# A change to a kernel

A Trainium2 kernel in raw Bass for eight cores. Each change is traced through the code before it is run; then its result is given, and at the end why.

## The reference

~~~python
import numpy as np
import jax
import jax.numpy as jnp
def _softmax(x, axis=-1):
    return jax.nn.softmax(x, axis=axis)
def _gelu(x):
    return jax.nn.gelu(x, approximate=True)
def _silu(x):
    return jax.nn.silu(x)
def _sigmoid(x):
    return jax.nn.sigmoid(x)
def _layernorm(x, axis=-1, eps=1e-5):
    m = jnp.mean(x, axis=axis, keepdims=True)
    v = jnp.var(x, axis=axis, keepdims=True)
    return (x - m) / jnp.sqrt(v + eps)
def _scatter_add(tgt, idx, src, axis=0):
    return tgt.at[idx].add(src)
def _segment_sum(src, seg, n):
    return jax.ops.segment_sum(src, seg, n)
kernel_name = 'mk_prb_d1_jaxref_1024_5067e7'
def setup_inputs(seed: int = 0):
    np.random.seed(seed)
    _w = jnp.asarray
    def _L0_attn_setup():
        import jax, jax.numpy as jnp
        import numpy as np
        B, S, D = (4, 2048, 1024)
        H, K = (16, 64)
        EPS = 0.001
        key = jax.random.key(seed)
        ks = jax.random.split(key, 11)
        s = 0.02
        return {'x': jax.random.normal(ks[0], (B, S, D), jnp.float32), 'Wq': jax.random.normal(ks[1], (D, H, K), jnp.float32) * s, 'bq': jnp.zeros((H, K), jnp.float32), 'Wk': jax.random.normal(ks[2], (D, H, K), jnp.float32) * s, 'bk': jnp.zeros((H, K), jnp.float32), 'Wv': jax.random.normal(ks[3], (D, H, K), jnp.float32) * s, 'bv': jnp.zeros((H, K), jnp.float32), 'Wo': jax.random.normal(ks[4], (H, K, D), jnp.float32) * s, 'bo': jnp.zeros((D,), jnp.float32), 'gamma': jnp.ones((D,), jnp.float32), 'beta': jnp.zeros((D,), jnp.float32)}
    _L0_attn_in = _L0_attn_setup()
    def _L0_ffn_setup():
        import jax, jax.numpy as jnp
        import numpy as np
        FF_DIM = 2048
        TOP_K = 2
        key = jax.random.key(seed)
        k1, k2, k3, k4 = jax.random.split(key, 4)
        B, S, D, E, F = (2, 2048, 1024, 8, FF_DIM)
        std = 0.006
        return {'x': jax.random.normal(k1, (B, S, D), dtype=jnp.float32), 'gate_w': jax.random.normal(k2, (D, E), dtype=jnp.float32) * 0.02, 'gate_up_w': jax.random.normal(k3, (E, D, 2 * F), dtype=jnp.float32) * std, 'down_w': jax.random.normal(k4, (E, F, D), dtype=jnp.float32) * std}
    _L0_ffn_in = _L0_ffn_setup()
    _d = {
        "L0_attn_x": _L0_attn_in["x"],
        "L0_attn_Wq": _L0_attn_in["Wq"],
        "L0_attn_bq": _L0_attn_in["bq"],
        "L0_attn_Wk": _L0_attn_in["Wk"],
        "L0_attn_bk": _L0_attn_in["bk"],
        "L0_attn_Wv": _L0_attn_in["Wv"],
        "L0_attn_bv": _L0_attn_in["bv"],
        "L0_attn_Wo": _L0_attn_in["Wo"],
        "L0_attn_bo": _L0_attn_in["bo"],
        "L0_attn_gamma": _L0_attn_in["gamma"],
        "L0_attn_beta": _L0_attn_in["beta"],
        "L0_ffn_gate_w": _L0_ffn_in["gate_w"],
        "L0_ffn_gate_up_w": _L0_ffn_in["gate_up_w"],
        "L0_ffn_down_w": _L0_ffn_in["down_w"],
    }
    _x0 = _d["L0_attn_x"]
    _d["L0_attn_x"] = jax.random.normal(jax.random.fold_in(jax.random.key(seed), 1), (2, 8192, 1024), dtype=_x0.dtype)
    del _x0
    return _d
def reference(L0_attn_x, L0_attn_Wq, L0_attn_bq, L0_attn_Wk, L0_attn_bk, L0_attn_Wv, L0_attn_bv, L0_attn_Wo, L0_attn_bo, L0_attn_gamma, L0_attn_beta, L0_ffn_gate_w, L0_ffn_gate_up_w, L0_ffn_down_w):
    def _L0_attn_ref(x, Wq, bq, Wk, bk, Wv, bv, Wo, bo, gamma, beta):
        import jax, jax.numpy as jnp
        import numpy as np
        B, S, D = (4, 2048, 1024)
        H, K = (16, 64)
        EPS = 0.001
        q = jnp.einsum('bsd,dhk->bshk', x, Wq) + bq
        k = jnp.einsum('bsd,dhk->bshk', x, Wk) + bk
        v = jnp.einsum('bsd,dhk->bshk', x, Wv) + bv
        scale = 1.0 / jnp.sqrt(jnp.asarray(K, x.dtype))
        scores = jnp.einsum('bqhk,bshk->bhqs', q, k) * scale
        attn = jax.nn.softmax(scores, axis=-1)
        ctx = jnp.einsum('bhqs,bshk->bqhk', attn, v)
        attn_out = jnp.einsum('bqhk,hkd->bqd', ctx, Wo) + bo
        y = x + attn_out
        mu = jnp.mean(y, axis=-1, keepdims=True)
        var = jnp.mean(jnp.square(y - mu), axis=-1, keepdims=True)
        return (y - mu) * jax.lax.rsqrt(var + EPS) * gamma + beta
    def _L0_ffn_ref(x, gate_w, gate_up_w, down_w):
        import jax, jax.numpy as jnp
        import numpy as np
        FF_DIM = 2048
        TOP_K = 2
        B, S, D = x.shape
        E = gate_up_w.shape[0]
        F = down_w.shape[1]
        x_flat = x.reshape(B * S, D)
        router_logits = x_flat @ gate_w
        router_probs = jax.nn.softmax(router_logits, axis=-1)
        top_k_probs, top_k_idx = jax.lax.top_k(router_probs, TOP_K)
        top_k_probs = top_k_probs / jnp.sum(top_k_probs, axis=-1, keepdims=True)
        gate_up = jnp.einsum('nd,edh->enh', x_flat, gate_up_w)
        gate_out = gate_up[..., :F]
        up_out = gate_up[..., F:]
        hidden = jax.nn.silu(gate_out) * up_out
        expert_out = jnp.einsum('enf,efd->end', hidden, down_w)
        out_t = jnp.transpose(expert_out, (1, 0, 2))
        sel = jnp.take_along_axis(out_t, top_k_idx[:, :, None], axis=1)
        output = jnp.sum(sel * top_k_probs[:, :, None], axis=1)
        return output.reshape(B, S, D)
    x = L0_attn_x
    xn = _layernorm(x, axis=-1)
    x = x + _L0_attn_ref(xn, L0_attn_Wq, L0_attn_bq, L0_attn_Wk, L0_attn_bk, L0_attn_Wv, L0_attn_bv, L0_attn_Wo, L0_attn_bo, L0_attn_gamma, L0_attn_beta) + _L0_ffn_ref(xn, L0_ffn_gate_w, L0_ffn_gate_up_w, L0_ffn_down_w)
    return x
~~~

## The kernel

This version passes the check below. Parts that the changes do not touch are left out, as marked.

~~~python
import numpy as np
from contextlib import ExitStack
import concourse.bass as bass
import concourse.mybir as mybir
from concourse.bass_utils import run_bass_kernel_spmd
F32 = mybir.dt.float32
BF16 = mybir.dt.bfloat16
I32 = mybir.dt.int32
U8 = mybir.dt.uint8
AF = mybir.ActivationFunctionType
ALU = mybir.AluOpType
AX = mybir.AxisListType
D = 1024
DC = 8
EXPERTS = 8
FF = 2048
FC = 16
EXP_BIAS = -20.0
S = 8192
Q = 2048
NT = S // 128
TQ = Q // 128
NCH = S // 512
OCH = Q // 512
NP = 8
NQB = Q // 512
KC = S // 128
STEPS = NQB * KC
NSTEP = NP * STEPS
BT = 256
NBK = (2 * Q + EXPERTS * (BT - 1)) // BT
NJ = Q // BT
NPIECE = 12
NRING = 12
PAST_END = 65536.0
PAST_ROW = 65536.0
NPC = 12 * EXPERTS
RC_J, RC_B, RC_P = 0, EXPERTS * NJ, EXPERTS * NJ + NBK * EXPERTS
RC_I = RC_P + NPIECE
RC_T = RC_I + EXPERTS
RC_N = RC_T + TQ
N_RO = 41
def expert_steps():
    st = []
    for b in range(NBK):
        st.append(("gu", b, 0))
        if b:
            st.append(("dn", b - 1, 0))
        st += [("gu", b, u) for u in range(1, 8)]
    return st + [("dn", NBK - 1, 0)]
def weight_pieces():
    out = []
    for kind, b, u in expert_steps():
        out += [(b, u)] if kind == "gu" else [(b, 8 + j) for j in range(4)]
    return out
def side_work():
    units = []
    for c in range(NCH):
        v = [("v", c, (j, h)) for j in range(4) for h in range(2)]
# ... lines 60 to 64 left out
    at, done = [], 0
    for g in range(STEPS):
        n = (g + 1) * len(units) // STEPS
        at.append(units[done:n])
        done = n
    return at
SIDE = side_work()
def gen_a(m, q):
    p, c = m // NCH, m % NCH
    if p == 0:
        return c
    return NCH + (NCH + OCH) * (p - 1) + (2 * c + q if c < OCH else OCH + c)
def chunk_loads(m):
    first = NCH + (m - NCH) % 3
    return (m - first) // 3 + 1
def build_program():
    nc = bass.Bass("TRN2", target_bir_lowering=False)
    d_x = nc.dram_tensor("x", [S, D], F32, kind="ExternalInput").ap()
    d_wq = nc.dram_tensor("wq", [NP, 128, D], F32, kind="ExternalInput").ap()
    d_wk = nc.dram_tensor("wk", [NP, 128, D], F32, kind="ExternalInput").ap()
    d_wv = nc.dram_tensor("wv", [NP, 128, D], F32, kind="ExternalInput").ap()
    d_wo = nc.dram_tensor("wo", [128, DC * D], F32, kind="ExternalInput").ap()
    d_bqr = nc.dram_tensor("bq_r", [128, NP], F32, kind="ExternalInput").ap()
    d_bkr = nc.dram_tensor("bk_r", [128, NP], F32, kind="ExternalInput").ap()
    d_bvr = nc.dram_tensor("bv_r", [NP, 128, 128], F32, kind="ExternalInput").ap()
    d_bo = nc.dram_tensor("bo", [1, D], F32, kind="ExternalInput").ap()
    d_gw = nc.dram_tensor("gatew_r", [128, DC * EXPERTS], F32, kind="ExternalInput").ap()
    d_gam = nc.dram_tensor("gamma_rep", [128, D], F32, kind="ExternalInput").ap()
    d_bet = nc.dram_tensor("beta_rep", [128, D], F32, kind="ExternalInput").ap()
    d_gup = nc.dram_tensor("gate_up", [EXPERTS, 128, 32, DC * 128], F32, kind="ExternalInput").ap()
    d_dwn = nc.dram_tensor("down", [EXPERTS, 128, FC * D], F32, kind="ExternalInput").ap()
    d_tri = nc.dram_tensor("tri", [128, 256], F32, kind="ExternalInput").ap()
    d_rc = nc.dram_tensor("rconst", [128, RC_N], F32, kind="ExternalInput").ap()
    d_idn = nc.dram_tensor("ident", [128, 128], F32, kind="ExternalInput").ap()
    d_one = nc.dram_tensor("ones", [1, 128], F32, kind="ExternalInput").ap()
    d_xnT = nc.dram_tensor("xnT", [NCH, 128, DC * 512], BF16, kind="Internal").ap()
    d_wsc = nc.dram_tensor("wsc", [EXPERTS * 128 * NPIECE, 4 * D], BF16, kind="Internal").ap()
    d_xno = nc.dram_tensor("xno", [Q, D], BF16, kind="Internal").ap()
    d_xs = nc.dram_tensor("xs", [NBK * BT, D], BF16, kind="Internal").ap()
    d_slot = nc.dram_tensor("slot", [NBK * BT, 2], F32, kind="Internal").ap()
    d_out = nc.dram_tensor("out", [Q, D], F32, kind="ExternalOutput").ap()
    with ExitStack() as ctx:
        en = ctx.enter_context
        def sb(name, n, dt, parts=128):
            return en(nc.sbuf_tensor(name, [parts, n], dt))
        idn = sb("idn", 128, BF16)
        gwb = sb("gwb", DC * EXPERTS, BF16)
        bqr = sb("bqr", NP, F32)
        bkr = sb("bkr", NP, F32)
        bvr = sb("bvr", 2 * 128, F32)
        bob = sb("bob", D, BF16, parts=1)
        onesb = sb("onesb", 128, BF16, parts=1)
        constv = sb("constv", 2, F32)
        stats = sb("stats", 2 * 12, F32)
        mv = sb("mv", 2 * NT, F32)
        lnt = sb("lnt", NT, F32)
        rstd = sb("rstd", NT, F32)
        nmr = sb("nmr", NT, F32)
        mv2 = sb("mv2", 4, F32)
# ... lines 124 to 127 left out
        idxb = sb("idxb", TQ, I32)
        widx = sb("widx", NBK * NPIECE, I32)
        slots = sb("slots", 4 * NBK, F32)
        slot_row = sb("slot_row", 2 * NBK, I32)
        arena = en(nc.sbuf_tensor("arena", [128, 196928], U8))
        abase = nc.lookup_mls(arena).memorylocations[0].addr
        def at(name, n, dt, off):
            return nc.alloc_sbuf_tensor_at(name, [128, n], dt, offset=abase + off)
        kt = [at("kt0", S, BF16, 82240), at("kt1", S, BF16, 0)]
        vx = [at("vx0", KC * 130, BF16, 98624), at("vx1", KC * 130, BF16, 16384)]
        qt_ = [at("qt0", Q, BF16, 115264), at("qt1", Q, BF16, 33024)]
        pt = at("pt", 4 * 1024, BF16, 37120)
        cx = at("cx", 2 * 520, F32, 45312)
        ctxb = at("ctxb", TQ * D, BF16, 49472)
        wqkv = at("wqkv", 2 * 3 * D, BF16, 119360)
        xnT = at("xnTs", 3 * DC * 512, BF16, 131648)
        xst = at("xst", 12 * D, F32, 0)
        xnb = at("xnb", 3 * D, BF16, 156224)
        ro = 180544
        lgm = at("lgm", TQ * EXPERTS, F32, ro)
        el = at("el", TQ * EXPERTS, F32, ro + 512)
        sel = at("sel", TQ * EXPERTS, F32, ro + 1024)
        rest = at("rest", TQ * EXPERTS, F32, ro + 1536)
        mask = at("mask", TQ * EXPERTS, F32, ro + 2048)
        routw = at("routw", TQ * EXPERTS, F32, ro + 2560)
        maskb = at("maskb", TQ * EXPERTS, BF16, ro + 3072)
        rank = at("rank", TQ * EXPERTS, F32, ro + 3584)
        cnt = at("cnt", TQ * EXPERTS, F32, ro + 4096)
        sumA = at("sumA", TQ * EXPERTS, F32, ro + 4608)
        sumB = at("sumB", TQ * EXPERTS, F32, ro + 5120)
        posm = at("posm", TQ * EXPERTS, F32, ro + 5632)
        prod = at("prod", TQ * EXPERTS, F32, ro + 6144)
        nblk = at("nblk", EXPERTS, F32, ro + 6656)
        bendA = at("bendA", EXPERTS, F32, ro + 6688)
        bendB = at("bendB", EXPERTS, F32, ro + 6720)
        boff = at("boff", EXPERTS, F32, ro + 6752)
        pmax = at("pmax", TQ, F32, ro + 6784)
        psm = at("psm", TQ, F32, ro + 6848)
        eb = at("eb", NBK, F32, ro + 6912)
        same = at("same", NBK, F32, ro + 7008)
        ebs = at("ebs", NBK, F32, ro + 7104)
        cmpj = at("cmpj", EXPERTS * NJ, F32, ro + 9856)
        cmpb = at("cmpb", NBK * EXPERTS, F32, ro + 7424)
        tri = at("tri_s", 256, BF16, ro + 8192)
        rcon = at("rcon", RC_N, F32, ro + 8704)
        chosen = at("chosen", 4 * TQ, F32, 172608)[:].rearrange("p (k t o) -> p k t o", k=2, t=TQ)
        zero = at("zero", D, BF16, ro + 10240)
        xown = at("xown", 2 * D, BF16, ro + 12288)
        wob = at("wob", DC * D, BF16, 180544)
        yf = at("yf", 2 * D, F32, 0)
        outst = at("outst", 2 * D, F32, 8192)
        xre = at("xre", 2 * D, F32, 16384)
        gamr = at("gamr", D, F32, 24576)
        betr = at("betr", D, F32, 28672)
        ctxt = at("ctxt", 2 * D, BF16, 32768)
        xtb = at("xtb", 3 * DC * BT, BF16, 36864)
        hidb = at("hidb", 2 * FC * BT, BF16, 49472)
        silb = at("silb", 2 * 512, F32, 65856)
        yst = at("yst", 2 * D, F32, 69952)
        ring = at("ring", NRING * 4 * D, BF16, 82240)
        slots3 = slots[:].rearrange("p (b o) -> p b o", o=2)
        psA = en(nc.psum_tensor("psA", [128, 2048], F32))
        psB = en(nc.psum_tensor("psB", [128, 1024], F32))
        psK = en(nc.psum_tensor("psK", [128, 512], F32))
        psV = en(nc.psum_tensor("psV", [128, 512], F32))
        def sem(name):
            return en(nc.semaphore(name))
        d_pre = sem("d_pre")
        d_w0 = [sem("d_w0_%d" % i) for i in range(2)]
        d_wo_ = sem("d_wo")
        d_xl = [sem("d_xl%d" % i) for i in range(12)]
        d_st = [sem("d_st%d" % i) for i in range(3)]
        d_xt = [sem("d_xt%d" % i) for i in range(3)]
        d_xn = sem("d_xn")
        d_z = sem("d_z")
        d_xo = [sem("d_xo%d" % i) for i in range(2)]
        d_sx = [sem("d_sx%d" % i) for i in range(2)]
        d_pc = [sem("d_pc%d" % i) for i in range(4)]
        d_o = [sem("d_o%d" % i) for i in range(2)]
        d_ow = [sem("d_ow%d" % i) for i in range(2)]
        d_xb = [sem("d_xb%d" % i) for i in range(3)]
        d_w = [sem("d_w%d" % i) for i in range(NRING)]
        d_yw = [sem("d_yw%d" % i) for i in range(2)]
        d_si = sem("d_si")
        d_sw = sem("d_sw")
        d_sl = sem("d_sl")
        t_tr = sem("t_tr")
        t_k = sem("t_k")
        t_v = sem("t_v")
        t_q = sem("t_q")
        t_lg = sem("t_lg")
        t_cn = sem("t_cn")
        t_s = sem("t_s")
        t_pv = sem("t_pv")
        t_ct = sem("t_ct")
        t_wo = sem("t_wo")
        t_gu = sem("t_gu")
# ... lines 225 to 237 left out
        g_xb = sem("g_xb")
        v_cst = sem("v_cst")
        v_bn = sem("v_bn")
        v_ag = sem("v_ag")
# ... lines 242 to 247 left out
        v_ro = sem("v_ro")
# ... lines 249 to 261 left out
        def xslot(n):
            return xst[:, (n % 12) * D:(n % 12 + 1) * D]
        def xn_tile(n):
            return ctxb[:, n * D:(n + 1) * D] if n < TQ else xnb[:, (n % 3) * D:(n % 3 + 1) * D]
        def chunk(m):
            return xnT[:, (m % 3) * DC * 512:(m % 3 + 1) * DC * 512]
        def chunk3(m):
            return chunk(m).rearrange("p (c n) -> p c n", c=DC)
        def weights(p, which):
            o = ((p % 2) * 3 + which) * D
            return wqkv[:, o:o + D]
        def v_chunk(p, c):
            return vx[p % 2][:].rearrange("p (k h o) -> p k h o", k=KC, h=2)[:, 4 * c:4 * c + 4, :, 0:64]
        def wo_out(t, half):
            if t % 2 == 0:
                return psB[:, half * 512:(half + 1) * 512]
            return (psK if half == 0 else psV)[:]
        def prog_sync(E):
            def load_tile(n):
                if n >= 12:
                    E.wait_ge(a_nm, n - 11)
                E.dma_start(out=xslot(n), in_=d_x[n * 128:(n + 1) * 128, :]).then_inc(d_xl[n % 12], 16)
            def store_chunk(c):
                E.wait_ge(a_ev, 4 * c + 4)
                E.dma_start(out=d_xnT[c], in_=chunk(c)).then_inc(d_st[c % 3], 16)
            for n in range(16):
                load_tile(n)
            for c in range(NCH):
                store_chunk(c)
                for n in range(16 + 4 * c, min(20 + 4 * c, NT)):
                    load_tile(n)
            for m in range(NCH, NP * NCH):
                c = m % NCH
                if m < 2 * NCH:
                    E.wait_ge(d_st[c % 3], 16 * (c // 3 + 1))
                if m - 3 < NCH:
                    E.wait_ge(d_st[m % 3], 16 * ((m - 3) // 3 + 1))
                    if m - 3 < OCH:
                        E.wait_ge(t_q, m - 2)
                E.wait_ge(t_k, gen_a(m - 3, 1 if (m - 3) % NCH < OCH and m - 3 >= NCH else 0) + 1)
                E.wait_ge(t_v, m - 2)
                E.dma_start(out=chunk(m), in_=d_xnT[c]).then_inc(d_xt[m % 3], 16)
            E.wait_ge(t_pv, NSTEP)
            E.wait_ge(v_ct, NP * NQB)
            for t in range(2):
                E.dma_start(out=xre[:, t * D:(t + 1) * D], in_=d_x[t * 128:(t + 1) * 128, :]).then_inc(d_o[t], 16)
            for i in range(2):
                E.wait_ge(d_sx[i], 16 * TQ)
            for t in range(2, TQ):
                E.wait_ge(a_xf, t - 1)
# ... lines 312 to 314 left out
            def load_block(b):
                E.dma_start_transpose(
                    out=xtb[:, (b % 3) * DC * BT:(b % 3 + 1) * DC * BT].rearrange("p (c n) -> p c n", c=DC),
                    in_=d_xs[b * BT:(b + 1) * BT, :]).then_inc(d_xb[b % 3], 16)
            for b in range(NBK):
                if b >= 3:
                    E.wait_ge(t_gu, 8 * (b - 2))
                load_block(b)
            for i in range(2):
                E.wait_ge(d_yw[i], 16 * NBK)
        def prog_gpsimd(E):
            def load_weights(p):
                for i, src in enumerate((d_wq, d_wk, d_wv)):
                    E.dma_start(out=weights(p, i), in_=src[p]).then_inc(d_w0[p % 2], 16)
                E.dma_start(out=bvr[:, (p % 2) * 128:(p % 2 + 1) * 128], in_=d_bvr[p]).then_inc(d_w0[p % 2], 16)
            E.dma_start(out=idn[:], in_=d_idn).then_inc(d_pre, 16)
            E.dma_start(out=bqr[:], in_=d_bqr).then_inc(d_pre, 16)
            E.dma_start(out=bkr[:], in_=d_bkr).then_inc(d_pre, 16)
            E.dma_start(out=gwb[:], in_=d_gw).then_inc(d_pre, 16)
            load_weights(0)
            E.dma_start(out=bob[:], in_=d_bo).then_inc(d_pre, 16)
            E.dma_start(out=onesb[:], in_=d_one).then_inc(d_pre, 16)
            E.dma_start(out=tri[:], in_=d_tri).then_inc(d_pre, 16)
            E.dma_start(out=rcon[:], in_=d_rc).then_inc(d_pre, 16)
            load_weights(1)
            E.wait_ge(a_nm, TQ)
            E.dma_start(out=d_xno.rearrange("(t p) d -> p t d", p=128),
                        in_=ctxb[:].rearrange("p (t d) -> p t d", t=TQ)).then_inc(d_xn, 16)
            E.wait_ge(v_cst, 2)
            E.wait_ge(t_s, 1)
            E.dma_start(out=d_xs.rearrange("(p n) d -> p n d", p=128),
                        in_=zero[:].unsqueeze(1).to_broadcast([128, NBK * BT // 128, D])).then_inc(d_z, 16)
            E.wait_ge(v_ro, N_RO)
            E.wait_ge(d_xn, 16)
            E.wait_ge(d_z, 16)
            for t in range(TQ):
                xo = xown[:, (t % 2) * D:(t % 2 + 1) * D]
                if t >= 2:
                    E.wait_ge(d_sx[t % 2], 32 * (t // 2))
                E.dma_start(out=xo, in_=d_xno[t * 128:(t + 1) * 128, :]).then_inc(d_xo[t % 2], 16)
                E.wait_ge(d_xo[t % 2], 16 * (t // 2 + 1))
                for idx in (idxa, idxb):
                    E.indirect_dma_start(
                        out=d_xs, out_offset=bass.IndirectOffsetOnAxis(ap=idx[:, t:t + 1], axis=0),
                        in_=xo, in_offset=None).then_inc(d_sx[t % 2], 16)
            E.wait_ge(v_tk, 3)
            E.dma_start(out=d_slot.rearrange("(p n) o -> p (n o)", p=128), in_=slots[:]).then_inc(d_si, 16)
            E.wait_ge(d_si, 16)
            for t in range(TQ):
                for k, idx in enumerate((idxa, idxb)):
                    E.indirect_dma_start(
                        out=d_slot, out_offset=bass.IndirectOffsetOnAxis(ap=idx[:, t:t + 1], axis=0),
                        in_=chosen[:, k, t, :], in_offset=None).then_inc(d_sw, 16)
            E.wait_ge(d_sw, 16 * 2 * TQ)
            E.dma_start(out=slots3, in_=d_slot.rearrange("(b p) o -> p b o", p=128)).then_inc(d_sl, 16)
            k = 0
            for p in range(NP - 1):
                if p + 2 < NP:
                    E.wait_ge(t_k, gen_a(NCH * p + NCH - 1, 0) + 1)
                    E.wait_ge(t_v, NCH * (p + 1))
                    E.wait_ge(v_v, NCH * (p + 1))
                    if p == 0:
                        E.wait_ge(t_q, OCH)
                    load_weights(p + 2)
                while k * (NP - 1) < NPC * (p + 1):
                    E.wait_ge(t_s, k * (NP - 1) * STEPS // NPC + 1)
                    e, sub = k // NPIECE, k % NPIECE
                    if sub < 8:
                        src = d_gup[e, :, 4 * sub:4 * sub + 4, :].rearrange("p c n -> p (c n)")
                    else:
                        src = d_dwn[e][:, (sub - 8) * 4 * D:(sub - 7) * 4 * D]
                    if k >= 4:
                        E.wait_ge(d_pc[k % 4], 16 * (k // 4))
                    E.dma_start(out=d_wsc.rearrange("(e p s) n -> e p s n", e=EXPERTS, p=128)[e, :, sub, :],
                                in_=src).then_inc(d_pc[k % 4], 16)
                    k += 1
            for i in range(2):
                E.wait_ge(d_sx[i], 16 * TQ)
            E.dma_start(out=wob[:], in_=d_wo).then_inc(d_wo_, 16)
            pieces = weight_pieces()
            last_row = E.to_reg(EXPERTS * 128 * NPIECE - 1)
            def load_piece(i):
                b, pc = pieces[i]
                if i >= NRING:
                    ob, op = pieces[i - NRING]
                    if op < 8:
                        E.wait_ge(t_gu, 8 * ob + op + 1)
                    else:
                        E.wait_ge(t_dp, 4 * ob + op - 8 + 1)
                sl = i % NRING
                E.indirect_dma_start(
                    out=ring[:, sl * 4 * D:(sl + 1) * 4 * D], out_offset=None, in_=d_wsc,
                    in_offset=bass.IndirectOffsetOnAxis(ap=widx[:, b * NPIECE + pc:b * NPIECE + pc + 1], axis=0),
                    bounds_check=last_row, oob_is_err=False).then_inc(d_w[sl], 16)
            for i in range(4):
                E.wait_ge(d_pc[i], 16 * NPC // 4)
            E.wait_ge(t_pv, (NP - 1) * STEPS)
            E.wait_ge(t_k, gen_a(NP * NCH - 1, 0) + 1)
            E.wait_ge(t_v, NP * NCH)
            for i in range(NRING):
                load_piece(i)
# ... lines 416 to 419 left out
            def add_beta(t):
                E.wait_ge(d_o[t % 2], 16 * (t // 2 + 1))
                if t >= 2:
                    E.wait_ge(d_ow[t % 2], 16 * (t // 2))
                E.tensor_tensor(out=outst[:, (t % 2) * D:(t % 2 + 1) * D], in0=xre[:, (t % 2) * D:(t % 2 + 1) * D],
                                in1=betr[:], op=ALU.add).then_inc(g_xb, 1)
# ... lines 426 to 434 left out
            def add_block(b):
                E.wait_ge(v_y0, b + 1)
                E.wait_ge(a_y, b + 1)
                for i in range(2):
                    if b:
                        E.wait_ge(d_yw[i], 16 * b)
                for i in range(2):
                    E.indirect_dma_start(
                        out=d_out, out_offset=bass.IndirectOffsetOnAxis(ap=slot_row[:, 2 * b + i:2 * b + i + 1], axis=0),
                        in_=yst[:, i * D:(i + 1) * D], in_offset=None, compute_op=ALU.add,
                        bounds_check=last_token, oob_is_err=False).then_inc(d_yw[i], 16)
            E.wait_ge(v_sr, 1)
            for i in range(2):
                E.wait_ge(d_ow[i], 16 * TQ // 2)
            for i in range(NRING, len(pieces)):
                b, pc = pieces[i]
                if pc == 4 and b >= 2:
                    add_block(b - 2)
                load_piece(i)
            add_block(NBK - 2)
            add_block(NBK - 1)
        def prog_tensor(E):
            def transpose_tile(n):
                E.wait_ge(a_nm, n + 1)
                if n >= 2:
                    E.wait_ge(a_ev, n - 1)
                o = (n % 2) * 1024
                for c in range(DC):
                    mm = E.matmul(psA[:, o + c * 128:o + (c + 1) * 128], xn_tile(n)[:, c * 128:(c + 1) * 128], idn[:],
                                  start=(c % 4 == 0), stop=(c % 4 == 3))
                mm.then_inc(t_tr, 1)
            def k_part(p, m, c):
                return E.matmul(psK[:], weights(p, 1)[:, c * 128:(c + 1) * 128], chunk3(m)[:, c, :],
                                start=(c == 0), stop=(c == DC - 1))
            def q_part(p, m, c, ps):
                return E.matmul(ps, weights(p, 0)[:, c * 128:(c + 1) * 128], chunk3(m)[:, c, :],
                                start=(c == 0), stop=(c == DC - 1))
            def v_part(p, m, j, c):
                return E.matmul(psV[:, j * 128:(j + 1) * 128], chunk3(m)[:, c, j * 128:(j + 1) * 128],
                                weights(p, 2)[:, c * 128:(c + 1) * 128],
                                start=(j == 0 and c == 0), stop=(j == 3 and c == DC - 1))
            def first_k(m):
                E.wait_ge(a_ev, 4 * m + 4)
                if m:
                    E.wait_ge(v_k, m)
                for c in range(DC):
                    mm = k_part(0, m, c)
                mm.then_inc(t_k, 1)
            def first_v(m):
                if m:
                    E.wait_ge(v_v, m)
                for j in range(4):
                    for c in range(DC):
                        mm = v_part(0, m, j, c)
                mm.then_inc(t_v, 1)
            def first_q(m):
# ... lines 491 to 495 left out
                for j in range(4):
                    n = 4 * m + j
                    for c in range(DC):
                        mm = E.matmul(psB[:, n * EXPERTS:(n + 1) * EXPERTS], chunk3(m)[:, c, j * 128:(j + 1) * 128],
                                      gwb[:, c * EXPERTS:(c + 1) * EXPERTS], start=(n == 0 and c == 0),
                                      stop=(n == TQ - 1 and c == DC - 1))
                mm.then_inc(t_lg, 1)
            E.wait_ge(d_pre, 128)
# ... lines 504 to 524 left out
            def scores(g):
                p, qb, kc = g // STEPS, g // KC % NQB, g % KC
                if g >= 2:
                    E.wait_ge(a_exp, g - 1)
                else:
                    E.wait_ge(a_ev, NT)
                if g % STEPS == 0:
                    E.wait_ge(v_k, gen_a(NCH * p + NCH - 1, 0) + 1)
                    if p == 0:
                        E.wait_ge(v_q, OCH)
                for hh in range(2):
                    o = (g % 2) * 1024 + hh * 512
                    mm = E.matmul(psA[:, o:o + 512], kt[p % 2][hh * 64:hh * 64 + 64, kc * 128:(kc + 1) * 128],
                                  qt_[p % 2][hh * 64:hh * 64 + 64, qb * 512:(qb + 1) * 512],
                                  start=True, stop=True, tile_position=(hh * 64, 0))
                mm.then_inc(t_s, 1)
            def times_v(g):
                p, kc = g // STEPS, g % KC
                E.wait_ge(a_exp, g + 1)
                if kc == 0 and g:
                    E.wait_ge(v_cx, g // KC)
                if g == 0:
                    E.wait_ge(v_ro, N_RO)
                if g % STEPS == 0:
                    E.wait_ge(v_v, NCH * (p + 1))
                for hh in range(2):
                    for j in range(4):
                        po = (g % 4) * 1024 + hh * 512 + j * 128
                        vo = (kc * 2 + hh) * 65
                        mm = E.matmul(psB[:, hh * 512 + j * 65:hh * 512 + j * 65 + 65], pt[:, po:po + 128],
                                      vx[p % 2][:, vo:vo + 65], start=(kc == 0 and j == 0),
                                      stop=(kc == KC - 1 and j == 3))
                mm.then_inc(t_pv, 1)
# ... lines 558 to 592 left out
            def transpose_ctx(t):
                if t == 0:
                    E.wait_ge(v_ct, NP * NQB)
                    E.wait_ge(a_exp, NSTEP)
                    E.wait_ge(v_k, gen_a(NP * NCH - 1, 0) + 1)
                    E.wait_ge(v_v, NP * NCH)
                if t >= 2:
                    E.wait_ge(a_ct, t - 1)
# ... lines 601 to 606 left out
            def project_out(t):
                E.wait_ge(a_ct, t + 1)
                if t >= 2:
                    E.wait_ge(v_y, t - 1)
                for half in range(2):
                    for c in range(DC):
                        E.matmul(wo_out(t, half), ctxt[:, (t % 2) * D + c * 128:(t % 2) * D + (c + 1) * 128],
                                 wob[:, c * D + half * 512:c * D + half * 512 + 512], start=(c == 0), stop=False)
                    mm = E.matmul(wo_out(t, half), onesb[:], bob[0:1, half * 512:half * 512 + 512],
                                  start=False, stop=True)
                mm.then_inc(t_wo, 1)
# ... lines 618 to 663 left out
        def prog_scalar(E):
            def chunk_rstd(c):
                E.wait_ge(v_ag, 4 * c + 4)
                var = mv[:].rearrange("p (n o) -> p n o", o=2)[:, 4 * c:4 * c + 4, 1]
                E.activation(lnt[:, 4 * c:4 * c + 4], var, AF.Ln, bias=constv[:, 0:1]).then_inc(a_ln, 1)
                E.wait_ge(a_ln, c + 1)
                E.activation(rstd[:, 4 * c:4 * c + 4], lnt[:, 4 * c:4 * c + 4], AF.Exp, scale=-0.5).then_inc(a_rs, 1)
            def normalise(n):
                if n % 4 == 0:
                    E.wait_ge(v_nr, n // 4 + 1)
                if n - 3 >= TQ:
                    E.wait_ge(t_tr, n - 2)
                E.activation(xn_tile(n), xslot(n), AF.Identity, bias=nmr[:, n:n + 1],
                             scale=rstd[:, n:n + 1]).then_inc(a_nm, 1)
            def evacuate_tile(n):
                m = n // 4
                E.wait_ge(t_tr, n + 1)
                if n % 4 == 0 and m >= 3:
                    E.wait_ge(d_st[m % 3], 16 * (m // 3))
                    E.wait_ge(t_k, m - 2)
                    E.wait_ge(t_v, m - 2)
                    E.wait_ge(t_lg, min(m - 2, OCH))
                E.activation(chunk3(m)[:, :, (n % 4) * 128:(n % 4 + 1) * 128],
                             psA[:, (n % 2) * 1024:(n % 2 + 1) * 1024].rearrange("p (c n) -> p c n", c=DC),
                             AF.Copy).then_inc(a_ev, 1)
            E.wait_ge(v_cst, 1)
            chunk_rstd(0)
            for n in range(NT):
# ... lines 692 to 700 left out
            for g in range(NSTEP):
                E.wait_ge(t_s, g + 1)
                E.activation(pt[:, (g % 4) * 1024:(g % 4 + 1) * 1024], psA[:, (g % 2) * 1024:(g % 2 + 1) * 1024],
                             AF.Exp, bias=EXP_BIAS, scale=0.125).then_inc(a_exp, 1)
            def evacuate_ctx(t):
                E.wait_ge(t_ct, t + 1)
                if t >= 2:
                    E.wait_ge(t_wo, t - 1)
                else:
                    E.wait_ge(t_pv, NSTEP)
                E.activation(ctxt[:, (t % 2) * D:(t % 2 + 1) * D], psA[:, (t % 2) * 1024:(t % 2 + 1) * 1024],
                             AF.Copy).then_inc(a_ct, 1)
            def normalise_own(t):
                E.wait_ge(d_o[t % 2], 16 * (t // 2 + 1))
                if t >= 2:
                    E.wait_ge(v_out, t - 1)
                E.activation(yf[:, (t % 2) * D:(t % 2 + 1) * D], xre[:, (t % 2) * D:(t % 2 + 1) * D], AF.Identity,
                             bias=nmr[:, t:t + 1], scale=rstd[:, t:t + 1]).then_inc(a_xf, 1)
            def second_rstd(t):
                i = t % 2
                E.wait_ge(v_ag2, t + 1)
                E.activation(lnt2[:, i:i + 1], mv2[:, 2 * i + 1:2 * i + 2], AF.Ln,
                             bias=constv[:, 1:2]).then_inc(a_ln2, 1)
                E.wait_ge(a_ln2, t + 1)
                E.activation(rstd2[:, i:i + 1], lnt2[:, i:i + 1], AF.Exp, scale=-0.5).then_inc(a_rs2, 1)
# ... lines 726 to 751 left out
        def prog_vector(E):
            def tile_stats(n):
                E.wait_ge(d_xl[n % 12], 16 * (n // 12 + 1))
                so = (n % 2) * 12
                E.bn_stats(stats[:, so:so + 6], xslot(n)[:, 0:512])
                E.bn_stats(stats[:, so + 6:so + 12], xslot(n)[:, 512:1024]).then_inc(v_bn, 1)
            def tile_moments(n):
                so = (n % 2) * 12
                E.wait_ge(v_bn, n + 1)
                E.bn_aggr(mv[:, 2 * n:2 * n + 2], stats[:, so:so + 12]).then_inc(v_ag, 1)
            def evacuate_k(m):
                p, c = m // NCH, m % NCH
                E.wait_ge(t_k, gen_a(m, 0) + 1)
                E.tensor_scalar(out=kt[p % 2][:, c * 512:(c + 1) * 512], in0=psK[:], scalar1=bkr[:, p:p + 1],
                                scalar2=None, op0=ALU.add).then_inc(v_k, 1)
            def evacuate_q(m):
                p, c = m // NCH, m % NCH
                E.wait_ge(t_k, gen_a(m, 1) + 1)
                E.tensor_scalar(out=qt_[p % 2][:, c * 512:(c + 1) * 512], in0=psK[:], scalar1=bqr[:, p:p + 1],
                                scalar2=None, op0=ALU.add).then_inc(v_k, 1)
            def evacuate_first_q(c):
                E.wait_ge(t_q, c + 1)
                E.tensor_scalar(out=qt_[0][:, c * 512:(c + 1) * 512], in0=psB[:, 512:1024], scalar1=bqr[:, 0:1],
                                scalar2=None, op0=ALU.add).then_inc(v_q, 1)
            def evacuate_v(m):
                p, c = m // NCH, m % NCH
                E.wait_ge(t_v, m + 1)
                E.tensor_tensor(out=v_chunk(p, c), in0=psV[:].rearrange("p (j h o) -> p j h o", j=4, h=2),
                                in1=bvr[:, (p % 2) * 128:(p % 2 + 1) * 128].rearrange("p (h o) -> p h o", h=2)
                                .unsqueeze(1).to_broadcast([128, 4, 2, 64]), op=ALU.add).then_inc(v_v, 1)
            def by_token(t):
                return t[:].rearrange("p (t e) -> p t e", e=EXPERTS)
            def per_token(t):
                return t[:].unsqueeze(2).to_broadcast([128, TQ, EXPERTS])
            def route_logits():
                E.wait_ge(t_lg, OCH)
                lg = psB[:, 0:128].rearrange("p (t e) -> p t e", e=EXPERTS)
                E.tensor_reduce(pmax[:], lg, AX.X, ALU.max).then_inc(v_ro, 1)
                E.wait_ge(v_ro, 1)
                E.tensor_tensor(out=by_token(lgm), in0=lg, in1=per_token(pmax), op=ALU.subtract).then_inc(v_lg, 1)
            def token_rows():
                for k in range(2):
                    E.tensor_copy(chosen[:, k, :, 0], rcon[:, RC_T:RC_N]).then_inc(v_tk, 1)
            def route_choose():
                n = 1
                numbers = rcon[:, RC_I:RC_T].unsqueeze(1).to_broadcast([128, TQ, EXPERTS])
                E.wait_ge(a_rx, 1)
                for k in range(2):
# ... lines 800 to 841 left out
            def route_slots(n):
# ... lines 843 to 857 left out
                E.tensor_tensor(out=cmpj[:].rearrange("p (e j) -> p e j", j=NJ),
                                in0=total.unsqueeze(2).to_broadcast([128, EXPERTS, NJ]),
                                in1=rcon[:, RC_J:RC_B].rearrange("p (e j) -> p e j", j=NJ),
                                op=ALU.is_gt).then_inc(v_ro, 1)
# ... lines 862 to 875 left out
                E.tensor_tensor(out=cmpb[:].rearrange("p (b e) -> p b e", e=EXPERTS),
                                in0=bsrc[:].unsqueeze(1).to_broadcast([128, NBK, EXPERTS]),
                                in1=rcon[:, RC_B:RC_P].rearrange("p (b e) -> p b e", e=EXPERTS), op=ALU.is_le)
                E.tensor_sub(boff[:], bsrc[:], nblk[:]).then_inc(v_ro, 1)
                n += 1
                E.wait_ge(v_ro, n)
                E.tensor_reduce(eb[:], cmpb[:].rearrange("p (b e) -> p b e", e=EXPERTS), AX.X, ALU.add)
                E.tensor_scalar(out=boff[:], in0=boff[:], scalar1=float(BT), scalar2=1.0,
                                op0=ALU.mult, op1=ALU.add).then_inc(v_ro, 1)
                n += 1
# ... lines 886 to 888 left out
                E.tensor_tensor(out=by_token(posm), in0=by_token(rank),
                                in1=boff[:].unsqueeze(1).to_broadcast([128, TQ, EXPERTS]),
                                op=ALU.add).then_inc(v_ro, 1)
                n += 1
                E.wait_ge(v_ro, n)
                E.tensor_copy(ebs[:, 0:1], eb[:, 0:1])
                E.tensor_tensor(out=same[:, 1:NBK], in0=eb[:, 1:NBK], in1=eb[:, 0:NBK - 1],
                                op=ALU.is_equal).then_inc(v_ro, 1)
                n += 1
                E.wait_ge(v_ro, n)
                E.scalar_tensor_tensor(out=ebs[:, 1:NBK], in0=same[:, 1:NBK], scalar=PAST_END, in1=eb[:, 1:NBK],
                                       op0=ALU.mult, op1=ALU.add).then_inc(v_ro, 1)
                n += 1
                E.wait_ge(v_ro, n)
                E.tensor_tensor(out=widx[:].rearrange("p (b s) -> p b s", s=NPIECE),
                                in0=ebs[:].unsqueeze(2).to_broadcast([128, NBK, NPIECE]),
                                in1=rcon[:, RC_P:RC_I].unsqueeze(1).to_broadcast([128, NBK, NPIECE]),
                                op=ALU.add).then_inc(v_ro, 1)
                n += 1
# ... lines 908 to 915 left out
                E.wait_ge(v_ro, n)
                E.tensor_scalar(out=idxa[:], in0=pmax[:], scalar1=-1.0, scalar2=None, op0=ALU.add)
                E.tensor_sub(psm[:], psm[:], pmax[:])
                E.tensor_tensor(out=by_token(prod), in0=by_token(posm), in1=per_token(pmax),
                                op=ALU.is_equal).then_inc(v_ro, 1)
                n += 1
                E.wait_ge(v_ro, n)
                E.tensor_scalar(out=idxb[:], in0=psm[:], scalar1=-1.0, scalar2=None, op0=ALU.add)
                E.tensor_mul(prod[:], prod[:], routw[:]).then_inc(v_ro, 1)
                n += 1
                E.wait_ge(v_ro, n)
                E.tensor_reduce(chosen[:, 0, :, 1], by_token(prod), AX.X, ALU.add).then_inc(v_ro, 1)
                n += 1
                E.wait_ge(v_ro, n)
                E.tensor_sub(prod[:], routw[:], prod[:]).then_inc(v_ro, 1)
                n += 1
                E.wait_ge(v_ro, n)
                E.tensor_reduce(chosen[:, 1, :, 1], by_token(prod), AX.X, ALU.add).then_inc(v_ro, 1)
                assert n + 1 == N_RO
            E.memset(constv[:, 0:1], 1e-5)
            E.memset(constv[:, 1:2], 1e-3).then_inc(v_cst, 1)
            E.memset(zero[:], 0.0).then_inc(v_cst, 1)
            E.memset(slots3[:, :, 1:2], 0.0)
            E.memset(slots3[:, :, 0:1], PAST_ROW).then_inc(v_tk, 1)
            E.memset(vx[0][:].rearrange("p (k o) -> p k o", o=65)[:, :, 64:65], 1.0)
            E.wait_ge(d_pre, 128)
            n_ro = 0
            for c in range(NCH + 3):
                for t in range(4):
                    n = 4 * c + t
                    if n < NT:
                        tile_stats(n)
                    if c >= 3:
                        if t == 0:
                            evacuate_k(c - 3)
                        elif t == 1:
                            if c == 3:
                                E.wait_ge(d_w0[0], 64)
                            evacuate_v(c - 3)
                        elif t == 2 and c - 3 < OCH:
                            evacuate_first_q(c - 3)
                    if n < NT:
                        tile_moments(n)
# ... lines 959 to 963 left out
                if c == 5:
                    token_rows()
                elif c == 6:
                    route_logits()
                elif c == 8:
                    n_ro = route_choose()
                elif c == 10:
                    route_slots(n_ro)
            E.wait_ge(a_nm, NT)
            E.memset(vx[1][:].rearrange("p (k o) -> p k o", o=65)[:, :, 64:65], 1.0)
            def finish_block(n):
                p, qb = n // NQB, n % NQB
                co = (n % 2) * 520
                E.wait_ge(t_pv, KC * (n + 1))
                E.tensor_copy(cx[:, co:co + 260], psB[:, 0:260])
                E.tensor_copy(cx[:, co + 260:co + 520], psB[:, 512:772]).then_inc(v_cx, 1)
                E.wait_ge(v_cx, n + 1)
                cx3 = cx[:, co:co + 520].rearrange("p (i o) -> p i o", o=65)
                E.reciprocal(rden[:], cx3[:, :, 64]).then_inc(v_rd, 1)
                E.wait_ge(v_rd, n + 1)
                if n == 0:
                    E.wait_ge(d_xn, 16)
                for hh in range(2):
                    dst = ctxb[:].rearrange("p (t n) -> p t n", t=TQ)[:, 4 * qb:4 * qb + 4,
                                                                      p * 128 + hh * 64:p * 128 + hh * 64 + 64]
                    op = E.tensor_tensor(out=dst, in0=cx3[:, 4 * hh:4 * hh + 4, 0:64],
                                         in1=rden[:, 4 * hh:4 * hh + 4].unsqueeze(2).to_broadcast([128, 4, 64]),
                                         op=ALU.mult)
                op.then_inc(v_ct, 1)
            for g in range(NSTEP):
                if g >= 2 and (g - 2) % KC == KC - 1:
                    finish_block((g - 2) // KC)
                if g < NSTEP - STEPS:
                    for kind, c, i in SIDE[g % STEPS]:
                        m = NCH * (g // STEPS + 1) + c
                        if kind == "k" and i == DC - 1:
                            evacuate_k(m)
                        elif kind == "q" and i == DC - 1:
                            evacuate_q(m)
                        elif kind == "v" and i == (3, 1):
                            evacuate_v(m)
            finish_block(NP * NQB - 1)
            E.wait_ge(d_sl, 16)
            E.tensor_copy(slot_row[:], slots3[:, :, 0]).then_inc(v_sr, 1)
# ... lines 1008 to 1031 left out
            for kind, b, u in expert_steps():
                if kind == "gu":
                    n = 8 * b + u
                    E.wait_ge(a_sil, n + 1)
                    ho = (b % 2) * FC * BT + u * 512
                    E.tensor_mul(hidb[:, ho:ho + 512], silb[:, (n % 2) * 512:(n % 2 + 1) * 512],
                                 psA[:, (n % 2) * 1024 + 512:(n % 2) * 1024 + 1024]).then_inc(v_hid, 1)
                else:
# ... lines 1040 to 1043 left out
                    w = slots3[:, 2 * b, 1:2]
                    E.tensor_scalar(out=yst[:, 0:512], in0=acc[0], scalar1=w, scalar2=None, op0=ALU.mult)
                    E.tensor_scalar(out=yst[:, 512:D], in0=acc[1], scalar1=w, scalar2=None,
                                    op0=ALU.mult).then_inc(v_y0, 1)
        with nc.Block() as block:
# ... lines 1049 to 1054 left out
def make_in_maps(n_cores, L0_attn_x, Wq, bq, Wk, bk, Wv, bv, Wo, bo,
                 gamma, beta, gate_w, gate_up_w, down_w):
    f32 = np.float32
    X = np.asarray(L0_attn_x, f32)
    def rows(w):
        return np.ascontiguousarray(np.asarray(w, f32).reshape(DC, 128, D).transpose(1, 0, 2).reshape(128, DC * D))
    def by_pair(w):
        return np.ascontiguousarray(np.asarray(w, f32).reshape(DC, 128, NP, 128)
                                    .transpose(2, 1, 0, 3).reshape(NP, 128, D))
    wq, wk, wv, wo = by_pair(Wq), by_pair(Wk), by_pair(Wv), rows(Wo)
    bqr = np.ascontiguousarray(np.asarray(bq, f32).reshape(NP, 128).T)
    bkr = np.ascontiguousarray(np.asarray(bk, f32).reshape(NP, 128).T)
    bvr = np.ascontiguousarray(np.broadcast_to(np.asarray(bv, f32).reshape(NP, 1, 128), (NP, 128, 128)))
    bo_ = np.ascontiguousarray(np.asarray(bo, f32).reshape(1, D))
    gw = np.ascontiguousarray(
# ... lines 1070 to 1084 left out
    rconst[:, RC_J:RC_B] = np.tile(np.arange(NJ) * BT, EXPERTS)
    rconst[:, RC_B:RC_P] = np.repeat(np.arange(NBK), EXPERTS)
    rconst[:, RC_P:RC_I] = np.arange(128)[:, None] * NPIECE + np.arange(NPIECE)[None, :]
    rconst[:, RC_I:RC_T] = np.arange(EXPERTS)
    rconst[:, RC_T:] = np.arange(128)[:, None] + 128 * np.arange(TQ)[None, :]
    n_q = X.shape[1] // Q
    in_maps = []
# ... lines 1092 to 1116 left out
~~~

## The check

Each version is built for the chip and then run in the instruction-level simulator with its race detector on. The run must end, and the outputs must be finite and agree with the reference within bounds. A version can fail by a data race, a semaphore race, a deadlock, NaN or inf, wrong values, a read of memory that it has not written, or a refusal by the build. The simulator fills memory that was never written with NaN and refuses most reads of bytes that still belong to an earlier tile.

## Change 1, to the kernel above

~~~diff
--- before.py
+++ after.py
@@ -35,6 +35,7 @@
 PAST_END = 65536.0
 PAST_ROW = 65536.0
 NPC = 12 * EXPERTS
+CAST_AT, CAST_EVERY = 224, 16
 RC_J, RC_B, RC_P = 0, EXPERTS * NJ, EXPERTS * NJ + NBK * EXPERTS
 RC_I = RC_P + NPIECE
 RC_T = RC_I + EXPERTS
@@ -99,7 +100,6 @@
     d_one = nc.dram_tensor("ones", [1, 128], F32, kind="ExternalInput").ap()
     d_xnT = nc.dram_tensor("xnT", [NCH, 128, DC * 512], BF16, kind="Internal").ap()
     d_wsc = nc.dram_tensor("wsc", [EXPERTS * 128 * NPIECE, 4 * D], BF16, kind="Internal").ap()
-    d_xno = nc.dram_tensor("xno", [Q, D], BF16, kind="Internal").ap()
     d_xs = nc.dram_tensor("xs", [NBK * BT, D], BF16, kind="Internal").ap()
     d_slot = nc.dram_tensor("slot", [NBK * BT, 2], F32, kind="Internal").ap()
     d_out = nc.dram_tensor("out", [Q, D], F32, kind="ExternalOutput").ap()
@@ -171,8 +171,6 @@
         tri = at("tri_s", 256, BF16, ro + 8192)
         rcon = at("rcon", RC_N, F32, ro + 8704)
         chosen = at("chosen", 4 * TQ, F32, 172608)[:].rearrange("p (k t o) -> p k t o", k=2, t=TQ)
-        zero = at("zero", D, BF16, ro + 10240)
-        xown = at("xown", 2 * D, BF16, ro + 12288)
         wob = at("wob", DC * D, BF16, 180544)
         yf = at("yf", 2 * D, F32, 0)
         outst = at("outst", 2 * D, F32, 8192)
@@ -198,9 +196,6 @@
         d_xl = [sem("d_xl%d" % i) for i in range(12)]
         d_st = [sem("d_st%d" % i) for i in range(3)]
         d_xt = [sem("d_xt%d" % i) for i in range(3)]
-        d_xn = sem("d_xn")
-        d_z = sem("d_z")
-        d_xo = [sem("d_xo%d" % i) for i in range(2)]
         d_sx = [sem("d_sx%d" % i) for i in range(2)]
         d_pc = [sem("d_pc%d" % i) for i in range(4)]
         d_o = [sem("d_o%d" % i) for i in range(2)]
@@ -338,25 +333,13 @@
             E.dma_start(out=rcon[:], in_=d_rc).then_inc(d_pre, 16)
             load_weights(1)
             E.wait_ge(a_nm, TQ)
-            E.dma_start(out=d_xno.rearrange("(t p) d -> p t d", p=128),
-                        in_=ctxb[:].rearrange("p (t d) -> p t d", t=TQ)).then_inc(d_xn, 16)
-            E.wait_ge(v_cst, 2)
+            E.wait_ge(v_ro, N_RO)
             E.wait_ge(t_s, 1)
-            E.dma_start(out=d_xs.rearrange("(p n) d -> p n d", p=128),
-                        in_=zero[:].unsqueeze(1).to_broadcast([128, NBK * BT // 128, D])).then_inc(d_z, 16)
-            E.wait_ge(v_ro, N_RO)
-            E.wait_ge(d_xn, 16)
-            E.wait_ge(d_z, 16)
             for t in range(TQ):
-                xo = xown[:, (t % 2) * D:(t % 2 + 1) * D]
-                if t >= 2:
-                    E.wait_ge(d_sx[t % 2], 32 * (t // 2))
-                E.dma_start(out=xo, in_=d_xno[t * 128:(t + 1) * 128, :]).then_inc(d_xo[t % 2], 16)
-                E.wait_ge(d_xo[t % 2], 16 * (t // 2 + 1))
                 for idx in (idxa, idxb):
                     E.indirect_dma_start(
                         out=d_xs, out_offset=bass.IndirectOffsetOnAxis(ap=idx[:, t:t + 1], axis=0),
-                        in_=xo, in_offset=None).then_inc(d_sx[t % 2], 16)
+                        in_=xn_tile(t), in_offset=None).then_inc(d_sx[t % 2], 16)
             E.wait_ge(v_tk, 3)
             E.dma_start(out=d_slot.rearrange("(p n) o -> p (n o)", p=128), in_=slots[:]).then_inc(d_si, 16)
             E.wait_ge(d_si, 16)
@@ -376,18 +359,19 @@
                     if p == 0:
                         E.wait_ge(t_q, OCH)
                     load_weights(p + 2)
-                while k * (NP - 1) < NPC * (p + 1):
-                    E.wait_ge(t_s, k * (NP - 1) * STEPS // NPC + 1)
+                while k < NPC and CAST_AT + CAST_EVERY * k < STEPS * (p + 1):
+                    E.wait_ge(t_s, CAST_AT + CAST_EVERY * k + 1)
                     e, sub = k // NPIECE, k % NPIECE
                     if sub < 8:
                         src = d_gup[e, :, 4 * sub:4 * sub + 4, :].rearrange("p c n -> p (c n)")
                     else:
                         src = d_dwn[e][:, (sub - 8) * 4 * D:(sub - 7) * 4 * D]
-                    if k >= 4:
-                        E.wait_ge(d_pc[k % 4], 16 * (k // 4))
+                    if k >= 2:
+                        E.wait_ge(d_pc[(k - 2) % 4], 16 * ((k - 2) // 4 + 1))
                     E.dma_start(out=d_wsc.rearrange("(e p s) n -> e p s n", e=EXPERTS, p=128)[e, :, sub, :],
                                 in_=src).then_inc(d_pc[k % 4], 16)
                     k += 1
+            assert k == NPC
             for i in range(2):
                 E.wait_ge(d_sx[i], 16 * TQ)
             E.dma_start(out=wob[:], in_=d_wo).then_inc(d_wo_, 16)
@@ -934,7 +918,6 @@
                 assert n + 1 == N_RO
             E.memset(constv[:, 0:1], 1e-5)
             E.memset(constv[:, 1:2], 1e-3).then_inc(v_cst, 1)
-            E.memset(zero[:], 0.0).then_inc(v_cst, 1)
             E.memset(slots3[:, :, 1:2], 0.0)
             E.memset(slots3[:, :, 0:1], PAST_ROW).then_inc(v_tk, 1)
             E.memset(vx[0][:].rearrange("p (k o) -> p k o", o=65)[:, :, 64:65], 1.0)
@@ -982,7 +965,8 @@
                 E.reciprocal(rden[:], cx3[:, :, 64]).then_inc(v_rd, 1)
                 E.wait_ge(v_rd, n + 1)
                 if n == 0:
-                    E.wait_ge(d_xn, 16)
+                    for i in range(2):
+                        E.wait_ge(d_sx[i], 16 * TQ)
                 for hh in range(2):
                     dst = ctxb[:].rearrange("p (t n) -> p t n", t=TQ)[:, 4 * qb:4 * qb + 4,
                                                                       p * 128 + hh * 64:p * 128 + hh * 64 + 64]
~~~

### Trace

**1. The hunks, in order.**
- `CAST_AT, CAST_EVERY = 224, 16` is added.
- `d_xno` leaves DRAM.
- `zero` and `xown` leave the arena (from `ro + 10240` and `ro + 12288`).
- Semaphores `d_xn`, `d_z` and `d_xo` go.
- In `prog_gpsimd`, three things go: the store of `ctxb` to `d_xno`, the zero fill of `d_xs`, and the reload into `xown`. The scatters now read `xn_tile(t)`. The order becomes `a_nm`, `v_ro`, `t_s`.
- The weight cast runs at step `CAST_AT + CAST_EVERY * k`, with a wait on the cast two earlier and `assert k == NPC`.
- `prog_vector` loses `E.memset(zero[:], 0.0).then_inc(v_cst, 1)`.
- `finish_block(0)` waits on `d_sx` in place of `d_xn`.

**2. Removed names.** Do any printed uses remain? `d_xno`, `zero`, `xown`, `d_z`, `d_xo` and `d_xn` all lose their printed users in the diff. `v_cst` now ends at 1. The printed waits are Scalar's `E.wait_ge(v_cst, 1)` and the deleted `E.wait_ge(v_cst, 2)`. The left-out parts of `prog_gpsimd`, `prog_scalar` and `prog_sync` cannot be checked for others. No printed wait asks for 2.

**3. The new scatter source.** For t = 0, `xn_tile(0)` is `ctxb[:, 0:1024]`; t = 8 gives `[8192:9216]`; t = 15 gives `[15360:16384]`. Every t is below TQ = 16, so `xnb` is never chosen. The operand is a [128, 1024] BF16 SBUF slice and `d_xs` is BF16, so there is no cast; index and shape match the old `xo`. Scalar writes it in `normalise(n)` with `.then_inc(a_nm, 1)`, and Pool holds `E.wait_ge(a_nm, TQ)`. `idxa` and `idxb` are written before the final `v_ro`, covered by `E.wait_ge(v_ro, N_RO)`. The source is ready.

**4. Can `ctxb` be overwritten during a scatter?** The next printed writer is `finish_block`, with `dst = ctxb[:]...`. At n = 0 it waits for 16 × 16 = 256 on each `d_sx`. Each semaphore receives 8 tiles × 2 indices × 16 = 256. Only the full total satisfies the wait, so no partial completion can stand in for another DMA. Later blocks follow on Vector's queue. Closed by `E.wait_ge(d_sx[i], 16 * TQ)`.

**5. Does that wait form a cycle?** The scatters need `a_nm`, `v_ro = 41` and `t_s >= 1`. Vector finishes routing in the prologue, at c = 10, before the `for g` loop; `finish_block(0)` is reached at g = 65. `scores(0)` waits on `a_ev`, `v_k` and `v_q`, all supplied in the prologue. The printed lines of `scores` do not wait for `finish_block(0)`. Pool issues the scatters before any weight wait. No cycle appears in these lines.

**6. Cast schedule.** STEPS = 4 × 64 = 256. At p = 0, k = 0 is at 224 and k = 1 at 240; k = 2 is at 256 and stops. At p = 1, k runs 2 to 17, the last at 496. At p = 6 the limit is 1792; k = 95 is at 224 + 1520 = 1744. Hence k reaches 96 = NPC and the assertion holds. The last wait is `t_s >= 1745`, below NSTEP = 2048.

Could Pool now feed weights too late? `load_weights(2)` precedes the casts of p = 0. `load_weights(3)` follows a wait of at most `t_s >= 241`, and its own `t_k`, `t_v` and `v_v` waits belong to projections done beside the first 256 steps. Its first use is beside steps 512 to 767. The same spacing repeats up to p = 5, so no printed wait closes a loop.

**7. Cast semaphores.** k = 2 waits for `d_pc[0] >= 16`; k = 6 waits for `d_pc[0] >= 32`; k = 95 waits on cast 93 through `d_pc[1] >= 16 * 24 = 384`. Cast k shares its semaphore with k - 4, and cast k - 4 was awaited before k - 2 was issued. Two casts in flight therefore use different semaphores. The final wait is 16 × 96 // 4 = 384 on each, which matches 24 casts.

**8. Which rows of `d_xs` are written?** NBK = (4096 + 8 × 255) // 256 = 6136 // 256 = 23, so `d_xs` has 5888 rows. The scatters are 16 tiles × 2 indices × 128 rows = 4096 row writes at most. The deleted `E.dma_start(out=d_xs.rearrange(...), in_=zero...` wrote all 5888. No printed line now writes the remaining rows, at least 1792 of them. `d_xs` is `kind="Internal"`, so no input fills it either.

**9. Are those rows read?** `load_block(b)` in `prog_sync` reads `in_=d_xs[b * BT:(b + 1) * BT, :]` for every b in `range(NBK)`: rows 0–255 at b = 0, 2816–3071 at b = 11, 5632–5887 at b = 22. There is no bounds check and no skip of padding. The 23 trips cover all 5888 rows. `E.wait_ge(d_sx[i], 16 * TQ)` orders the reads after the scatters, so there is no race on the written rows; it does nothing for rows without a writer. Since at most 4096 rows receive data, the unwritten read happens for any routing and on any schedule.

**10. Does a later line make it harmless?** The `d_slot` prefill sets weight 0 and row `PAST_ROW`, and `add_block` uses `bounds_check=last_token, oob_is_err=False`, so a padding result would be dropped rather than added to `d_out`. That protects the destination, after the read. A weight of 0 does not clean NaN: `E.tensor_scalar(out=yst[:, 0:512], in0=acc[0], scalar1=w...` multiplies NaN by 0 and keeps NaN. The expert matmuls are not printed. If tokens stay on separate output columns and then separate partitions, valid tokens would remain clean. The outputs could therefore be finite although `load_block` reads unwritten bytes. The check names a read of unwritten memory as a failure in itself.

**11. The slot table.** `slots[:]` still fills all of `d_slot`, through `v_tk` and `d_si`, before the scatters into it. It was not given the treatment `d_xs` was.

**12. Arena and the remaining order.** `wob` at 180544 covers the routing area; Pool waits for both `d_sx` totals before loading it, as well as `d_sw`. The removed tensors only free bytes. Moving `v_ro` before `t_s` is safe: both are satisfied independently of Pool's later work.

**13. Weighing.** The new `ctxb` source, the semaphore totals and the cast cadence all close. The fault that stands is the missing fill of `d_xs`: at least 1792 rows reach the first consumer, `dma_start_transpose`, with no writer. It is certain on every schedule and met before any arithmetic. The doubt is whether the check tolerates padding rows whose results are dropped. The forecast is a read of never-written memory.

Verdict before the run: it reads memory that it has not written, or goes out of bounds (chance of passing: 24 in 100).

### Result

The version produced NaN or inf.

~~~text
NonfiniteError: xs has 49152 nan elements, 18.75%
~~~

## Trying a fix

Steps 8 and 9 found it: `xs` is `d_xs`. The 49152 NaN elements are 48 rows of D = 1024, and 18.75% of one 256-row `load_block` read. The repair must define every padding row before the scatters, so the deleted fill returns there.

~~~diff
--- before.py
+++ after.py
@@ -172,4 +172,5 @@
         rcon = at("rcon", RC_N, F32, ro + 8704)
         chosen = at("chosen", 4 * TQ, F32, 172608)[:].rearrange("p (k t o) -> p k t o", k=2, t=TQ)
+        zero = at("zero", D, BF16, ro + 10240)
         wob = at("wob", DC * D, BF16, 180544)
         yf = at("yf", 2 * D, F32, 0)
@@ -197,4 +198,5 @@
         d_st = [sem("d_st%d" % i) for i in range(3)]
         d_xt = [sem("d_xt%d" % i) for i in range(3)]
+        d_z = sem("d_z")
         d_sx = [sem("d_sx%d" % i) for i in range(2)]
         d_pc = [sem("d_pc%d" % i) for i in range(4)]
@@ -334,6 +336,10 @@
             load_weights(1)
             E.wait_ge(a_nm, TQ)
+            E.wait_ge(v_cst, 2)
+            E.wait_ge(t_s, 1)
+            E.dma_start(out=d_xs.rearrange("(p n) d -> p n d", p=128),
+                        in_=zero[:].unsqueeze(1).to_broadcast([128, NBK * BT // 128, D])).then_inc(d_z, 16)
             E.wait_ge(v_ro, N_RO)
-            E.wait_ge(t_s, 1)
+            E.wait_ge(d_z, 16)
             for t in range(TQ):
                 for idx in (idxa, idxb):
@@ -919,4 +925,5 @@
             E.memset(constv[:, 0:1], 1e-5)
             E.memset(constv[:, 1:2], 1e-3).then_inc(v_cst, 1)
+            E.memset(zero[:], 0.0).then_inc(v_cst, 1)
             E.memset(slots3[:, :, 1:2], 0.0)
             E.memset(slots3[:, :, 0:1], PAST_ROW).then_inc(v_tk, 1)
~~~

The fill writes all 5888 rows, `d_z` lands before any scatter, and `load_block` still follows all scatters, so no row lacks a writer. `zero` takes its former 2048 bytes, free until `wob` loads after `d_sx`. `v_cst` reaches 2 without Pool's help, so no cycle forms. The direct `ctxb` scatters and the new cast cadence remain, and a fault in them that the NaN hid is the remaining risk. Chance of passing: 92 in 100.

The patched version passed the check.

The run confirms that the returned fill cures the fault beside the direct `ctxb` scatters and the new cast cadence; it was not run on a chip. It gives up the removal of the fill of `d_xs`, of `zero`, its memset and `d_z`. The try's "must define every padding row before the scatters" is too strong: a fill of padding rows alone could come later, before `load_block`. A fill of all of `d_xs` has to come first. `d_slot` keeps its prefill.

## Why change 1 failed

The deciding rule is the check's own: never-written memory holds NaN, and most reads of such memory fail, as `load_block`'s read of `d_xs` does here, even where the result is later dropped. Before the change the full fill of `d_xs` gave every row a finite value. `E.wait_ge(d_z, 16)` kept that fill from landing over scattered rows.

On a chip (not run) padding rows would hold old bytes. `PAST_ROW`, with `bounds_check=last_token, oob_is_err=False`, points to their results being dropped, but the expert matmuls and the definition of `last_token` are left out, so harm is not settled.

The trace in hindsight. The forecast had the cause right, but expected it reported as an unwritten read; the result reports NaN in `xs`. Steps 8 and 9 decided it, and the patched version bears them out: with the fill back, the check passes.

Step 13 is false in "met before any arithmetic": `load_block` follows `E.wait_ge(t_pv, NSTEP)`, so 2048 attention steps come first; it precedes the expert arithmetic.

The result settles step 13's doubt about tolerated padding: it is refused. Step 10's account of the expert matmuls rested on left-out lines and stays open.

To carry over. When a change removes a prefill of a scatter target in DRAM, compare the rows the scatters can write with the rows later loads read; dropping padding results at the output does not make the padding finite at that read.
